# Shorter start-up for the first group: direct on-chip stacking of the delta parts and a split first injection

A Trainium2 kernel in raw Bass, reviewed for correctness before it was run.

## The reference

~~~python
import numpy as np
import jax
import jax.numpy as jnp
def _softmax(x, axis=-1):
    return jax.nn.softmax(x, axis=axis)
def _gelu(x):
    return jax.nn.gelu(x, approximate=True)
def _silu(x):
    return jax.nn.silu(x)
def _sigmoid(x):
    return jax.nn.sigmoid(x)
def _layernorm(x, axis=-1, eps=1e-05):
    m = jnp.mean(x, axis=axis, keepdims=True)
    v = jnp.var(x, axis=axis, keepdims=True)
    return (x - m) / jnp.sqrt(v + eps)
def _scatter_add(tgt, idx, src, axis=0):
    return tgt.at[idx].add(src)
def _segment_sum(src, seg, n):
    return jax.ops.segment_sum(src, seg, n)
kernel_name = 'mk_audio_tower_d1_tok_audfeat256_r4_027551'
def setup_inputs(seed: int=0):
    np.random.seed(seed)
    _w = jnp.asarray
    def _rec_inputs():
        import jax
        import jax.numpy as jnp
        _rk = jax.random.key(seed)
        x = -0.000520686 + 1.00062 * jax.random.normal(jax.random.fold_in(_rk, 1), (128, 375, 64), jnp.float32)
        return x
    x = _rec_inputs()
    def _L0_tok_setup():
        import jax, jax.numpy as jnp
        import numpy as np
        BATCH = 2
        SEQ = 1024
        D_MODEL = 64
        N_STATE = 64
        DT_RANK = 1
        NUM_LAYERS = 3
        def _ssm_layer(x, A_log, Dp, W_dbc, W_dt, b_dt):
            A = -jnp.exp(A_log)
            dbc = jnp.einsum('ble,ce->blc', x, W_dbc)
            delta, Bm, Cm = jnp.split(dbc, [DT_RANK, DT_RANK + N_STATE], axis=-1)
            delta = jax.nn.softplus(jnp.einsum('blr,er->ble', delta, W_dt) + b_dt)
            dA = jnp.exp(delta[..., None] * A)
            dBx = (delta * x)[..., None] * Bm[:, :, None, :]
            def combine(c1, c2):
                a1, h1 = c1
                a2, h2 = c2
                return (a1 * a2, h1 * a2 + h2)
            _, hs = jax.lax.associative_scan(combine, (dA, dBx), axis=1)
            y = jnp.einsum('blen,bln->ble', hs, Cm)
            return y + Dp * x
        key = jax.random.key(seed)
        kx, kw1, kw2 = jax.random.split(key, 3)
        x = jax.random.normal(kx, (BATCH, SEQ, D_MODEL), dtype=jnp.float32)
        A_log = jnp.broadcast_to(jnp.log(jnp.arange(1, N_STATE + 1, dtype=jnp.float32)), (NUM_LAYERS, D_MODEL, N_STATE)).copy()
        D = jnp.ones((NUM_LAYERS, D_MODEL), dtype=jnp.float32)
        W_dbc = 0.02 * jax.random.normal(kw1, (NUM_LAYERS, DT_RANK + 2 * N_STATE, D_MODEL), dtype=jnp.float32)
        W_dt = 0.02 * jax.random.normal(kw2, (NUM_LAYERS, D_MODEL, DT_RANK), dtype=jnp.float32)
        b_dt = jnp.zeros((NUM_LAYERS, D_MODEL), dtype=jnp.float32)
        return {'x': x, 'A_log': A_log, 'D': D, 'W_dbc': W_dbc, 'W_dt': W_dt, 'b_dt': b_dt}
    _L0_tok_all = _L0_tok_setup()
    _L0_tok_in = {k: v for k, v in _L0_tok_all.items() if k in ('A_log', 'D', 'W_dbc', 'W_dt', 'b_dt')}
    del _L0_tok_all
    def _L0_attn_setup():
        import jax, jax.numpy as jnp
        import numpy as np
        B_SZ, L, H, P = (16, 256, 64, 64)
        DT_MIN, DT_MAX = (0.001, 0.1)
        def _binop(ei, ej):
            ai, bi = ei
            aj, bj = ej
            return (aj * ai, aj * bi + bj)
        key = jax.random.key(seed)
        ks = jax.random.split(key, 6)
        u = jax.random.normal(ks[0], (B_SZ, L, H), dtype=jnp.float32)
        Lambda_re = -0.5 * jnp.ones((P,), jnp.float32)
        Lambda_im = jnp.pi * jnp.arange(P, dtype=jnp.float32)
        Bp = jax.random.normal(ks[1], (P, H, 2), jnp.float32) / jnp.sqrt(2.0 * H)
        Cp = jax.random.normal(ks[2], (H, P, 2), jnp.float32) / jnp.sqrt(2.0 * P)
        D = jax.random.normal(ks[3], (H,), jnp.float32)
        log_step = jax.random.uniform(ks[4], (P, 1), jnp.float32) * (jnp.log(DT_MAX) - jnp.log(DT_MIN)) + jnp.log(DT_MIN)
        return {'u': u, 'Lambda_re': Lambda_re, 'Lambda_im': Lambda_im, 'B': Bp, 'C': Cp, 'D': D, 'log_step': log_step}
    _L0_attn_all = _L0_attn_setup()
    _L0_attn_in = {k: v for k, v in _L0_attn_all.items() if k in ('Lambda_re', 'Lambda_im', 'B', 'C', 'D', 'log_step')}
    del _L0_attn_all
    def _L0_ffn_setup():
        import jax, jax.numpy as jnp
        import numpy as np
        B, K, D = (128, 16, 64)
        E = 32
        H = int(D * 0.25)
        key = jax.random.key(seed)
        ks = jax.random.split(key, 7)
        d_rs = D ** (-0.5)
        h_rs = H ** (-0.5)
        x = jax.random.normal(ks[0], (B, K, D), dtype=jnp.float32)
        router_w = jax.random.uniform(ks[1], (E, D), jnp.float32, -d_rs, d_rs)
        router_b = jax.random.uniform(ks[2], (E,), jnp.float32, -d_rs, d_rs)
        W1 = jax.random.uniform(ks[3], (E, D, H), jnp.float32, -h_rs, h_rs)
        b1 = jax.random.uniform(ks[4], (E, H), jnp.float32, -h_rs, h_rs)
        W2 = jax.random.uniform(ks[5], (E, H, D), jnp.float32, -d_rs, d_rs)
        b2 = jax.random.uniform(ks[6], (E, D), jnp.float32, -d_rs, d_rs)
        return {'x': x, 'router_w': router_w, 'router_b': router_b, 'W1': W1, 'b1': b1, 'W2': W2, 'b2': b2}
    _L0_ffn_all = _L0_ffn_setup()
    _L0_ffn_in = {k: v for k, v in _L0_ffn_all.items() if k in ('router_w', 'router_b', 'W1', 'b1', 'W2', 'b2')}
    del _L0_ffn_all
    return {'x': x, 'L0_tok_A_log': _L0_tok_in['A_log'], 'L0_tok_D': _L0_tok_in['D'], 'L0_tok_W_dbc': _L0_tok_in['W_dbc'], 'L0_tok_W_dt': _L0_tok_in['W_dt'], 'L0_tok_b_dt': _L0_tok_in['b_dt'], 'L0_attn_Lambda_re': _L0_attn_in['Lambda_re'], 'L0_attn_Lambda_im': _L0_attn_in['Lambda_im'], 'L0_attn_B': _L0_attn_in['B'], 'L0_attn_C': _L0_attn_in['C'], 'L0_attn_D': _L0_attn_in['D'], 'L0_attn_log_step': _L0_attn_in['log_step'], 'L0_ffn_router_w': _L0_ffn_in['router_w'], 'L0_ffn_router_b': _L0_ffn_in['router_b'], 'L0_ffn_W1': _L0_ffn_in['W1'], 'L0_ffn_b1': _L0_ffn_in['b1'], 'L0_ffn_W2': _L0_ffn_in['W2'], 'L0_ffn_b2': _L0_ffn_in['b2']}
def reference(x, L0_tok_A_log, L0_tok_D, L0_tok_W_dbc, L0_tok_W_dt, L0_tok_b_dt, L0_attn_Lambda_re, L0_attn_Lambda_im, L0_attn_B, L0_attn_C, L0_attn_D, L0_attn_log_step, L0_ffn_router_w, L0_ffn_router_b, L0_ffn_W1, L0_ffn_b1, L0_ffn_W2, L0_ffn_b2):
    import jax
    import jax.numpy as jnp
    def _L0_tok_ref(x, A_log, D, W_dbc, W_dt, b_dt):
        import jax, jax.numpy as jnp
        import numpy as np
        BATCH = 2
        SEQ = 1024
        D_MODEL = 64
        N_STATE = 64
        DT_RANK = 1
        NUM_LAYERS = 3
        def _ssm_layer(x, A_log, Dp, W_dbc, W_dt, b_dt):
            A = -jnp.exp(A_log)
            dbc = jnp.einsum('ble,ce->blc', x, W_dbc)
            delta, Bm, Cm = jnp.split(dbc, [DT_RANK, DT_RANK + N_STATE], axis=-1)
            delta = jax.nn.softplus(jnp.einsum('blr,er->ble', delta, W_dt) + b_dt)
            dA = jnp.exp(delta[..., None] * A)
            dBx = (delta * x)[..., None] * Bm[:, :, None, :]
            def combine(c1, c2):
                a1, h1 = c1
                a2, h2 = c2
                return (a1 * a2, h1 * a2 + h2)
            _, hs = jax.lax.associative_scan(combine, (dA, dBx), axis=1)
            y = jnp.einsum('blen,bln->ble', hs, Cm)
            return y + Dp * x
        for i in range(NUM_LAYERS):
            x = _ssm_layer(x, A_log[i], D[i], W_dbc[i], W_dt[i], b_dt[i])
            if i < NUM_LAYERS - 1:
                b, l, d = x.shape
                x = x[:, :l // 2 * 2].reshape(b, l // 2, 2, d).mean(axis=2)
        return x
    def _L0_attn_ref(u, Lambda_re, Lambda_im, B, C, D, log_step):
        import jax, jax.numpy as jnp
        import numpy as np
        B_SZ, L, H, P = (16, 256, 64, 64)
        DT_MIN, DT_MAX = (0.001, 0.1)
        def _binop(ei, ej):
            ai, bi = ei
            aj, bj = ej
            return (aj * ai, aj * bi + bj)
        Lambda = Lambda_re + 1j * Lambda_im
        B_tilde = B[..., 0] + 1j * B[..., 1]
        C_tilde = C[..., 0] + 1j * C[..., 1]
        Delta = jnp.exp(log_step[:, 0])
        Lambda_bar = jnp.exp(Lambda * Delta)
        B_bar = ((Lambda_bar - 1.0) / Lambda)[:, None] * B_tilde
        Bu = jnp.einsum('ph,blh->blp', B_bar, u.astype(B_bar.dtype))
        Lam = jnp.broadcast_to(Lambda_bar, Bu.shape)
        _, xs = jax.lax.associative_scan(_binop, (Lam, Bu), axis=1)
        ys = 2.0 * jnp.einsum('hp,blp->blh', C_tilde, xs).real
        return ys + D * u
    def _L0_ffn_ref(x, router_w, router_b, W1, b1, W2, b2):
        import jax, jax.numpy as jnp
        import numpy as np
        B, K, D = (128, 16, 64)
        E = 32
        H = int(D * 0.25)
        xf = x.reshape(-1, D)
        logits = xf @ router_w.T + router_b
        idx = jnp.argmax(logits, axis=-1)
        w1t = jnp.take(W1, idx, axis=0)
        h = jnp.einsum('nd,ndh->nh', xf, w1t) + jnp.take(b1, idx, axis=0)
        h = jax.nn.relu(h)
        w2t = jnp.take(W2, idx, axis=0)
        out = jnp.einsum('nh,nhd->nd', h, w2t) + jnp.take(b2, idx, axis=0)
        out = jax.nn.relu(out)
        return out.reshape(x.shape)
    h = _L0_tok_ref(x, L0_tok_A_log, L0_tok_D, L0_tok_W_dbc, L0_tok_W_dt, L0_tok_b_dt)
    h = h + _L0_attn_ref(_layernorm(h, axis=-1), L0_attn_Lambda_re, L0_attn_Lambda_im, L0_attn_B, L0_attn_C, L0_attn_D, L0_attn_log_step)
    h = h + _L0_ffn_ref(_layernorm(h, axis=-1), L0_ffn_router_w, L0_ffn_router_b, L0_ffn_W1, L0_ffn_b1, L0_ffn_W2, L0_ffn_b2)
    return h
_drawn_inputs = setup_inputs
def setup_inputs(seed=0):
    import zlib
    import numpy as np
    out = dict(_drawn_inputs(seed))
    spreads = {'L0_tok_D': (1.0, 0.2), 'L0_tok_b_dt': (0.0, 0.37), 'L0_attn_Lambda_re': (-0.5, 0.6)}
    factors = {'L0_tok_A_log': 11.594, 'L0_tok_W_dt': 49.625, 'L0_ffn_b1': 3.786}
    for name, (base, spread) in spreads.items():
        noise = np.random.default_rng([zlib.crc32(name.encode()), seed]).standard_normal(out[name].shape)
        drawn = base * np.exp(spread * noise) if base else spread * noise
        out[name] = jnp.asarray(drawn.astype(out[name].dtype))
    for name, factor in factors.items():
        out[name] = (out[name] * factor).astype(out[name].dtype)
    return out
~~~

## The kernel before

This version passed the check below.

Parts that the change does not touch are left out, as marked.

~~~python
import concourse.bass as bass
from concourse import mybir
from contextlib import ExitStack
FP32 = mybir.dt.float32
BF16 = mybir.dt.bfloat16
ALU = mybir.AluOpType
ACT = mybir.ActivationFunctionType
D = 64
NS = 64
P = 128
LAYERS = 3
LENGTHS = (372, 186, 93)
W0 = 372
PAIR = 2 * W0
BANK = 512
PAIRS = D // 2
TILES_G = 4
TPAIRS = PAIRS // TILES_G
EPT = D // TILES_G
SLOTS = 3
CHUNK = 2
CHUNKS = PAIRS // CHUNK
HALVES = 2
PRODS = CHUNKS // HALVES
RING = 4
PARTS = 3
QR = P // TILES_G
TB = 16
CG = 4
KB = 6
FILLS = KB // 2
COLS_Z = KB * CG * TB
T3 = LENGTHS[2]
SEQS = W0 // T3
TOK = 124
NTOK = W0 // TOK
E_FFN, H_FFN = 32, 16
EXP_PER_TILE = P // H_FFN
TILES = E_FFN // EXP_PER_TILE
COLD = -1e30
TWO_PI = 6.283185307179586
# ... lines 42 to 44 left out
ROUND = 12582912.0
PI_LO = 3.1415925
EXPS_ON_JOINT_TABLE = 6
def known_below(n, limit):
    return isinstance(n, int) and n < limit
def tower(nc, io, hs, out_dram, n_batch):
# ... lines 51 to 59 left out
    with ctx:
        def sb(name, shape, dt=FP32):
            return ctx.enter_context(nc.sbuf_tensor(name, shape, dt))
        def ps(name, n):
            return ctx.enter_context(nc.psum_tensor(name, [P, n], FP32))
        def sem(name):
            return ctx.enter_context(nc.semaphore(name))
# ... lines 67 to 94 left out
        db = [ps(f"decay{i}", 2 * BANK) for i in range(SLOTS)]
        zb = ps("z_bank", BANK)
        prep = ps("prep_bank", BANK)
        dx_d = [nc.dram_tensor(f"dx_rows{i}", (P, W0), FP32, kind="Internal").ap() for i in range(2)]
        parts_d = nc.dram_tensor("delta_parts", (PARTS, P, W0), BF16, kind="Internal").ap()
        y_d = nc.dram_tensor("y_rows", (KB, TB, 2 * CG, D), FP32, kind="Internal").ap()
        s_first, s_const, s_cast, s_dout, s_zero = sem("first_constants_loaded"), sem("constants_loaded"), sem("spread_cast"), sem("d_out_ready"), sem("zeros_set")
        s_aexp, s_aneg = sem("a_exp"), sem("a_neg_ready")
        s_x0, s_x, s_xP = sem("first_x_loaded"), sem("x_loaded"), sem("x_reloaded")
        s_item, s_read = sem("item_written"), sem("item_read")
        s_abs, s_w, s_one, s_ln = sem("abs_done"), sem("w_done"), sem("one_done"), sem("ln_done")
        s_delta, s_dx, s_neg = sem("delta_summed"), sem("dx_done"), sem("neg_eye_ready")
        s_hi, s_rest, s_mid, s_rest2, s_lo = (sem("delta_hi"), sem("rest_summed"), sem("delta_mid"),
                                              sem("rest_of_rest_summed"), sem("delta_lo"))
        s_dxd, s_pd, s_stk = sem("dx_stored"), sem("parts_stored"), sem("stack_loaded")
        s_bc = [sem(f"broadcast{i}_loaded") for i in range(RING)]
        s_arg, s_dec, s_scan, s_u = sem("decay_args"), sem("decay_done"), sem("scan_done"), sem("u_done")
        s_z, s_zev = sem("z_written"), sem("z_read")
        s_diag, s_yT, s_Y, s_post, s_store = (sem("y_rows_stored"), sem("yT_loaded"), sem("Y_written"),
                                              sem("y_out_done"), sem("h_stored"))
        chunks = groups[-1]
        h3 = z_flat[0]
        w1, w2 = u[0][:, 0:TILES * P], u[0][:, TILES * P:TILES * (P + D)]
        b_re, b_im, c_re, c_im, center_w, mean_w, s5_diag = [
            u[0][:, TILES * (P + D) + i * P:TILES * (P + D) + (i + 1) * P] for i in range(7)]
        expand_f, b2 = u[1][:, 0:TILES * P], u[1][:, 1024:1152]
        rw, rb, rev = u[1][:, 1152:1216], u[1][0:1, 1216:1408], u[1][:, 1408:1600]
        ones_row, b1, eps = u[1][0:1, 1600:1728], u[1][:, 1728:1728 + TILES], u[1][:, 1740:1741]
        q = [u[2][:, i * W0:(i + 1) * W0] for i in range(4)]
        re, nim = [u[2][:, i * W0:(i + 1) * W0] for i in (4, 5)]
        fin, hot = u[2][:, 6 * W0:7 * W0], u[2][:, 7 * W0:8 * W0]
# ... lines 126 to 141 left out
        DEC = tables[:, 0:W0]
# ... lines 143 to 150 left out
        A = {n: sem("A_" + n) for n in ("xc", "sq", "var", "log", "rstd", "u", "bu", "du", "prod", "w", "z", "qpool", "qdve", "turned", "y", "h")}
        B = {n: sem("B_" + n) for n in ("xc", "sq", "var", "log", "rstd", "u", "logits", "pick", "coldT", "copied",
                                        "hid", "relu", "down", "fin", "out")}
        N_WEIGHTS, N_SMALL = 15, 2
# ... lines 155 to 168 left out
        FIRST_STEPS, OTHER_STEPS = (0, 1), (2, 3, None, *range(chunks - 2, chunks + 4))
        block = ctx.enter_context(nc.Block())
        N_FIRST, N_CONST = 3, 8
# ... lines 172 to 198 left out
        LAST = (LAYERS - 1, groups[-1] - 1)
        BEFORE_LAST = (LAYERS - 1, groups[-1] - 2)
        @block.sync
        def _(sp):
            def load_x(at, buf):
                l, g = at
                n = G(at)
                if not known_below(n, 2):
                    sp.wait_ge(s_read, 3 * (n - 1))
                if l:
                    sp.wait_ge(s_store, 16 * (gbase[l - 1] + 2 * g + 2))
                sp.dma_start(xT[buf][:, :], source(at)).then_inc(s_x if n else s_x0, 16)
            def store_dx(at, buf):
                sp.wait_ge(s_dx, G(at) + 1)
                sp.dma_start(dx_d[buf], dx[:, :]).then_inc(s_dxd, 16)
            def store_parts(at):
                sp.wait_ge(s_lo, G(at) + 1)
                sp.dma_start(parts_d.rearrange("c p t -> p c t"), parts[:, :, :]).then_inc(s_pd, 16)
            def load_stack(at, buf):
                n = G(at)
                sp.wait_ge(s_pd, 16 * (n + 1))
                src = parts_d.rearrange("c (r q) t -> (c r) q t", q=TILES_G)
                sp.dma_start(stk[buf][0:PARTS * QR, :, :], src).then_inc(s_stk, 16)
            def broadcast(at, buf, c):
                n = G(at)
                prod, half = divmod(c, HALVES)
                if c == 0:
                    sp.wait_ge(s_dxd, 16 * (n + 1))
                if not known_below(n, 1) or prod >= RING:
                    sp.wait_ge(s_scan, PAIRS * n + CHUNK * (c + 1 - HALVES * RING))
                rows = dx_d[buf].rearrange("(b c e) t -> b c (e t)", b=2, e=2 * CHUNK)
                for b in range(2):
                    src = rows[b, c:c + 1, :].broadcast_to([NS, CHUNK * PAIR])
                    dst = u[prod % RING][b:P:2, half * CHUNK * PAIR:(half + 1) * CHUNK * PAIR]
                    sp.dma_start(dst, src).then_inc(s_bc[prod % RING], 16)
            def diagonal(at, buf, t):
                n = G(at)
                if t == 0:
                    sp.wait_ge(s_zev, FILLS * TILES_G * (n + 1))
                src = z_sb[buf][t:P:TB, :, t, :]
                dst = y_d.rearrange("k t j e -> t j k e")[t]
                sp.dma_start(dst, src).then_inc(s_diag, 16)
            def load_yT(at):
                n = G(at)
                sp.wait_ge(s_diag, 16 * TB * (n + 1))
                sp.dma_start(yT[:, :, :], y_d.rearrange("k t (g b) e -> (t g) k (b e)", b=2)).then_inc(s_yT, 16)
            def reload_x(at):
                n = G(at)
                if not known_below(n, 1):
                    sp.wait_ge(s_post, n)
                sp.dma_start(xP[:, :], source(at)).then_inc(s_xP, 16)
            def store_h(at):
                l, g = at
                n = W0 // 2 if pair_mean[l] else W0
                sp.wait_ge(s_post, G(at) + 1)
                sp.dma_start(hs[l][:, bass.ds(g * n, n)], y_out[:, 0:n]).then_inc(s_store, 16)
            def body(half, turn, here, prev, before, after):
                for c in range(CHUNKS):
                    broadcast(here, half, c)
                    if c == 0:
                        store_parts(here)
                    if c == 2:
                        load_stack(here, half)
                    if c == 4 and after and after != (0, 1):
                        load_x(after, 1 - half)
                    if c == 7 and before:
                        store_h(before)
                    if c == 8 and prev:
                        reload_x(prev)
                    if 10 <= c < 15 and prev:
                        for t in range((0, 3, 7, 10, 13)[c - 10], (3, 7, 10, 13, 16)[c - 10]):
                            diagonal(prev, 1 - half, t)
                    if c == 13 and after:
                        store_dx(after, 1 - half)
                    if c == 15 and prev:
                        load_yT(prev)
            first = (0, 0)
            sp.dma_start(s5c, io["s5c"]).then_inc(m_small, 16)
            sp.dma_start(times, io["times"]).then_inc(m_small, 16)
# ... lines 278 to 281 left out
            for dst, src in ((wB, io["wB"]), (wC, io["wC"]), (a_log, io["a_log"]), (d_diag, io["d_diag"])):
                sp.dma_start(dst[:, :, :], src.rearrange("l p m -> p l m")).then_inc(s_const, 16)
            sp.dma_start(own[:, :], io["own"]).then_inc(s_const, 16)
            sp.dma_start(tmap[:, :], io["tmap"]).then_inc(s_const, 16)
# ... lines 286 to 292 left out
            for dst, name in ((center_w, "center_w"), (mean_w, "mean_w"), (b_re, "b_re"), (b_im, "b_im"), (s5_diag, "s5_diag"),
                              (c_re, "c_re"), (c_im, "c_im"), (rw, "rw"), (rb, "rb"), (rev, "rev"), (expand_f, "expand"),
                              (b2, "b2"), (b1, "b1"), (w1, "w1"), (w2, "w2")):
                sp.dma_start(dst, io[name]).then_inc(m_load, 16)
            first, last = 2, chunks - 2
            sp.wait_ge(s_diag, 16 * TB * G(LAST))
# ... lines 299 to 306 left out
            store_h(LAST)
            sp.wait_ge(s_store, 16 * gbase[LAYERS])
            sp.dma_start(h3[:, last * W0:chunks * W0], hs[-1][:, last * W0:]).then_inc(m_h3[2], 16)
            with sp.Fori(0, chunks) as c:
                sp.wait_ge(B["fin"], c + 1)
                sp.dma_start(out_dram[:, bass.ds(c * W0, W0)], fin).then_inc(B["out"], 16)
            sp.wait_ge(B["out"], 16 * chunks)
        @block.tensor
        def _(pe):
            pe.wait_ge(s_first, 16 * N_FIRST)
            pe.wait_ge(s_zero, 5)
            def spread_delta(at, buf, turn, p):
                l, _ = at
                n = G(at)
                T = LENGTHS[l]
                if p == 0:
                    pe.wait_ge(s_stk, 16 * (n + 1))
                if p >= SLOTS or not known_below(n, 1):
                    pe.wait_ge(s_scan, PAIRS * n + p - SLOTS + 1)
                q, i = divmod(p, TPAIRS)
                slot = pair_slot(turn, p).rearrange("p (e s t) -> p e s t", e=2, t=T)
                src = stk[buf][0:PARTS * QR, :, :].rearrange("p r (s t) -> p r s t", t=T)
                for e in range(2):
                    er = 2 * i + e
                    nc.tensor.matmul(slot[:, e, :, 1:], spread[0:PARTS * QR, TILES_G * q + er // TILES_G, :],
                                     src[:, er % TILES_G, :, 1:], start=True, stop=True).then_inc(s_arg, 1)
            def fill(at, buf, q, i, bank):
                n = G(at)
                f = FILLS * (TILES_G * n + q) + i
                if i == 0:
                    pe.wait_ge(s_scan, PAIRS * n + TPAIRS * (q + 1))
                    if q == 0:
# ... lines 339 to 341 left out
                for kk in range(2):
                    for g in range(CG):
                        t0 = TB * (CG * (2 * i + kk) + g)
                        h = hT[q % 2][:, t0:t0 + EPT * W0].rearrange("p (e t) -> p e t", t=W0)[:, :, 0:TB]
                        last = nc.tensor.matmul(bank[TB * 2 * g:TB * 2 * (g + 1), kk * EPT * TB:(kk + 1) * EPT * TB],
                                                Cst[buf][:, CG * (2 * i + kk) + g, :, :], h,
                                                start=True, stop=True, tile_position=(0, 2 * TB * g))
                last.then_inc(s_z, 1)
            def keep_busy(at, buf, q):
                if q or not known_below(G(at), 1):
                    pe.wait_ge(s_zev, FILLS * (TILES_G * G(at) + q))
                for _ in range(3):
                    nc.tensor.matmul(zb[:, 0:W0], spread[0:PARTS * QR, 0, :], stk[buf][0:PARTS * QR, 0, :],
                                     start=True, stop=True)
            def keep_busy_in_prep(at, buf, before):
                pe.wait_ge(s_post, G(before) + 1)
                for _ in range(3):
                    nc.tensor.matmul(prep[:, 0:W0], spread[0:PARTS * QR, 0, :], stk[buf][0:PARTS * QR, 0, :],
                                     start=True, stop=True)
            def item(at, buf, i):
                l, _ = at
                n = G(at)
# ... lines 364 to 369 left out
                elif i == 1:
                    pe.wait_ge(s_lo, n + 1)
                else:
                    pe.wait_ge(s_read, 3 * n + 2)
# ... lines 374 to 390 left out
            def take_off(at, i):
                n = G(at)
                if i == 0:
                    pe.wait_ge(s_hi, n + 1)
                    pe.wait_ge(s_dx, n + 1)
                else:
                    pe.wait_ge(s_mid, n + 1)
                nc.tensor.matmul(prep[:, 0:W0], eye[:, :], delta[:, :], start=True, stop=False)
                for j in range(i + 1):
                    last = nc.tensor.matmul(prep[:, 0:W0], neg_eye[:, :], parts[:, j, :], start=False, stop=(j == i))
                last.then_inc((s_rest, s_rest2)[i], 1)
            def times_D(at, after):
                l, _ = at
# ... lines 404 to 410 left out
                else:
                    nc.tensor.matmul(prep[:, 0:W0], d_diag[:, l, :], xP[:, :], start=True, stop=False)
            def to_channels(at, part):
                l, _ = at
                n = G(at)
# ... lines 416 to 423 left out
                if part == 2:
                    last.then_inc(s_Y, 1)
            def body(half, turn, here, prev, before, after):
                for p in range(PAIRS):
                    spread_delta(here, half, turn, p)
# ... lines 429 to 461 left out
            def last_fill(i):
                fill(LAST, 1, TILES_G - 1, i, last_fills[i])
            def mm(dst, wt, src, start=True, stop=True):
                return nc.tensor.matmul(dst, wt, src, start=start, stop=stop)
            def center(s, c, dst):
                if s is A:
                    if not known_below(c, 1):
                        pe.wait_ge(A["prod"], 4 * c)
                    if isinstance(c, int) and c in (0, 2, chunks - 2):
                        pe.wait_ge(m_h3[(0, 2, chunks - 2).index(c)], 16)
                else:
                    pe.wait_ge(A["h"], c + 1)
                    if not known_below(c, 1):
                        pe.wait_ge(B["pick"], 5 * c - 3)
                mm(dst, center_w, chunk(c)).then_inc(s["xc"], 1)
            def variance(s, c, dst, sq):
                pe.wait_ge(s["sq"], c + 1)
                if s is B and not known_below(c, 1):
                    pe.wait_ge(B["copied"], 2 * c)
                mm(dst, mean_w, sq).then_inc(s["var"], 1)
            def drive(c):
                pe.wait_ge(A["u"], c + 1)
# ... lines 484 to 493 left out
            def route(half, c):
# ... lines 495 to 497 left out
                for j in range(NTOK):
                    last = mm(bank_xb[0:TOK, n * j:n * (j + 1)], uB[half][:, TOK * j:TOK * (j + 1)], rw,
                              start=False, stop=(j == NTOK - 1))
                last.then_inc(B["logits"], 1)
            def turn(c):
                pe.wait_ge(B["pick"], 5 * c + 5)
                for j in range(NTOK):
                    last = nc.tensor.transpose(bank_vb[:, TOK * j:TOK * (j + 1)],
                                               cold_rows[0:TOK, P * j:P * (j + 1)], eye[0:TOK, 0:TOK])
                last.then_inc(B["coldT"], 1)
            def up(half, c, k):
                if k or not known_below(c, 1):
# ... lines 510 to 516 left out
                for b in range(2):
                    at = slice(D * b, D * b + E_FFN)
                    last = nc.tensor.matmul(bank_h[b], expand[at, k, :], coldT[at, :],
                                            start=False, stop=True, tile_position=(D * b, 0))
                last.then_inc(B["hid"], 1)
            def open_o(c):
                pe.wait_ge(B["copied"], 2 * c + 2)
# ... lines 524 to 526 left out
            def down(c, k):
                pe.wait_ge(B["relu"], 2 * (TILES * c + k + 1))
                for b in range(2):
                    last = nc.tensor.matmul(bank_o[D * b:D * (b + 1), :], w2[:, D * k:D * (k + 1)], hid[k % 2][b],
                                            start=False, stop=(k == TILES - 1), tile_position=(0, D * b))
                last.then_inc(B["down"], 1)
            def step(half, i):
                a, y, b, e = [stage(i, lag) for lag in range(4)]
# ... lines 535 to 573 left out
            pe.wait_ge(m_set, 3)
            pe.wait_ge(s_scan, PAIRS * gbase[LAYERS])
            mix_steps(pe, FIRST_STEPS, step)
            times_D(LAST, None)
            for i in range(3):
                to_channels(LAST, i)
            pe.wait_ge(s_zev, FILLS * TILES_G * gbase[LAYERS])
            pe.wait_ge(s_post, gbase[LAYERS])
            pe.wait_ge(m_expand, 1)
            mix_steps(pe, OTHER_STEPS, step)
        @block.scalar
        def _(act):
# ... lines 586 to 595 left out
            def decay(at, turn, p):
                l, g = at
                T = LENGTHS[l]
# ... lines 599 to 604 left out
                for e in range(2):
# ... lines 606 to 609 left out
                    last = nc.scalar.activation(bank, bank, ACT.Exp, scale=a_neg[:, l, c:c + 1])
                last.then_inc(s_dec, 1)
            def read_z(at, buf, q, i, bank):
                n = G(at)
                act.wait_ge(s_z, FILLS * (TILES_G * n + q) + i + 1)
                if q == 0 and i == 0 and not known_below(n, 2):
                    act.wait_ge(s_diag, 16 * TB * (n - 1))
                src = bank.rearrange("p (k e t) -> p k t e", k=2, e=EPT)
                nc.scalar.copy(z_sb[buf][:, 2 * i:2 * i + 2, :, q * EPT:(q + 1) * EPT], src).then_inc(s_zev, 1)
            def absolute(at):
                l, _ = at
# ... lines 621 to 623 left out
            def positive(at):
# ... lines 625 to 628 left out
                nc.scalar.activation(t_relu[:, :], prep[:, 0:W0], ACT.Relu, scale=sc, bias=bi).then_inc(s_read, 1)
            def take_B(at, buf):
                n = G(at)
                act.wait_ge(s_item, 3 * n + 2)
                if not known_below(n, 2):
                    act.wait_ge(s_u, PRODS * (n - 1))
                nc.scalar.copy(Bt[buf][:, :], prep[:, 0:W0]).then_inc(s_read, 1)
            def take_C(at, buf, b):
                n = G(at)
                if b == 0:
                    act.wait_ge(s_item, 3 * n + 3)
                    if not known_below(n, 2):
                        act.wait_ge(s_z, FILLS * TILES_G * (n - 1))
                ins = nc.scalar.activation(Cst[buf][:, :, b, :], prep[:, 0:COLS_Z].rearrange("p (k t) -> p k t", t=TB),
                                           ACT.Identity, scale=own[:, b:b + 1])
                if b == 1:
                    ins.then_inc(s_read, 1)
            def decayed(at):
                act.wait_ge(s_abs, G(at) + 1)
                if not known_below(G(at), 1):
                    act.wait_ge(s_delta, G(at))
                nc.scalar.activation(t_w[:, :], t_abs[:, :], ACT.Exp, scale=-1.0).then_inc(s_w, 1)
            def one_plus(at):
                act.wait_ge(s_w, G(at) + 1)
                nc.scalar.activation(t_one[:, :], t_w[:, :], ACT.Identity, scale=-1.0, bias=minus[:, 0:1]).then_inc(s_one, 1)
            def logarithm(at):
                act.wait_ge(s_w, G(at) + 1)
                nc.scalar.activation(t_ln[:, :], t_w[:, :], ACT.Ln, bias=1.0).then_inc(s_ln, 1)
            def high(at):
                n = G(at)
                act.wait_ge(s_delta, n + 1)
                if not known_below(n, 1):
                    act.wait_ge(s_pd, 16 * n)
                nc.scalar.copy(delta[:, :], prep[:, 0:W0])
                nc.scalar.copy(parts[:, 0, :], prep[:, 0:W0]).then_inc(s_hi, 1)
            def middle(at):
                act.wait_ge(s_rest, G(at) + 1)
                nc.scalar.copy(parts[:, 1, :], prep[:, 0:W0]).then_inc(s_mid, 1)
            def low(at):
                act.wait_ge(s_rest2, G(at) + 1)
                nc.scalar.copy(parts[:, 2, :], prep[:, 0:W0]).then_inc(s_lo, 1)
            def post(at):
                l, _ = at
                n = G(at)
                act.wait_ge(s_Y, n + 1)
                if not known_below(n, 1):
                    act.wait_ge(s_store, 16 * n)
                w = W0 // 2 if pair_mean[l] else W0
                nc.scalar.copy(y_out[:, 0:w], prep[:, 0:w]).then_inc(s_post, 1)
            def body(half, turn, here, prev, before, after):
                for p in range(PAIRS):
                    decay(here, turn, p)
# ... lines 681 to 707 left out
                        take_B(after, 1 - half)
                    if p in (19, 21):
                        take_C(after, 1 - half, (19, 21).index(p))
            first = (0, 0)
            absolute(first)
            positive(first)
            decayed(first)
            one_plus(first)
            logarithm(first)
            act.wait_ge(m_tab, 2)
            nc.scalar.activation(NSIN, red, ACT.Sin, scale=-1.0).then_inc(m_abig, 1)
            nc.scalar.activation(half_sin, red, ACT.Sin, scale=0.5).then_inc(m_abig, 1)
            nc.scalar.add_instruction(mybir.InstLoadActFuncSet(
                name=nc.get_next_instruction_name(), engine=mybir.EngineType.Activation, ins=[], outs=[],
                act_func_set_id=EXPS_ON_JOINT_TABLE))
            high(first)
            middle(first)
            low(first)
            act.wait_ge(s_const, 16 * N_CONST)
            take_B(first, 0)
            nc.scalar.activation(a_log[:, :, :], a_log[:, :, :], ACT.Exp).then_inc(s_aexp, 1)
            act.wait_ge(s_aexp, 1)
            nc.scalar.mul(a_neg[:, :, :], a_log[:, :, :], -1.0).then_inc(s_aneg, 1)
            for l in range(LAYERS):
                last = nc.scalar.mul(d_diag[:, l, :], d_diag[:, l, :], 0.5 if pair_mean[l] else 1.0)
            last.then_inc(s_dout, 1)
            take_C(first, 0, 0)
            take_C(first, 0, 1)
            act.wait_ge(s_aneg, 1)
            layer_bodies(act, body)
            def square(s, c, xc, sq):
                act.wait_ge(s["xc"], c + 1)
                nc.scalar.activation(sq, xc, ACT.Square).then_inc(s["sq"], 1)
            def inverse_std(s, c, src, log, dst):
                act.wait_ge(s["var"], c + 1)
                nc.scalar.activation(log, src, ACT.Ln, bias=eps).then_inc(s["log"], 1)
                act.wait_ge(s["log"], c + 1)
                nc.scalar.activation(dst, log, ACT.Exp, scale=-0.5).then_inc(s["rstd"], 1)
            def copy_cold(c):
                act.wait_ge(B["coldT"], c + 1)
# ... lines 748 to 755 left out
            def step(half, i):
# ... lines 757 to 765 left out
                if a is not None:
                    inverse_std(A, a, bank_v, lnA, rsA)
                if b is not None:
                    inverse_std(B, b, bank_vb[:, 0:W0], lnB, rsB)
                if known_below(i, 1):
                    for j in range(FILLS):
                        read_z(LAST, 1, TILES_G - 1, j, last_fills[j][:, :])
                if e is not None:
                    for k in range(1, TILES):
                        rectify(e, k)
            act.wait_ge(m_load, 16 * N_WEIGHTS)
            act.wait_ge(m_set, 3)
            mix_steps(act, FIRST_STEPS, step)
            nc.scalar.copy(expand, expand_f.rearrange("p (k m) -> p k m", m=P)).then_inc(m_expand, 1)
            post(LAST)
            act.wait_ge(s_pd, 16 * gbase[LAYERS])
            mix_steps(act, OTHER_STEPS, step)
        @block.vector
        def _(dve):
            tt = nc.vector.tensor_tensor
            nc.vector.memset(zero[:, :], 0.0).then_inc(s_zero, 1)
            nc.vector.memset(minus[:, :], -1.0).then_inc(s_zero, 1)
            nc.vector.memset(ones[:, :], 1.0).then_inc(s_neg, 1)
            nc.vector.memset(prep[:, :], 0.0).then_inc(s_zero, 1)
            for h in hT:
                nc.vector.memset(h[:, EPT * W0:EPT * W0 + TB], 0.0).then_inc(s_zero, 1)
            def scan(at, turn, p):
                n = G(at)
                q, i = divmod(p, TPAIRS)
                if i == 0 and (not known_below(n, 1) or q >= 2):
                    dve.wait_ge(s_z, FILLS * (TILES_G * n + q - 1))
                c, part = divmod(p, HALVES * CHUNK)
                if part == 0:
                    dve.wait_ge(s_u, PRODS * n + c + 1)
                dve.wait_ge(s_dec, PAIRS * n + p + 1)
                nc.vector.tensor_tensor_scan(hT[q % 2][:, i * PAIR:(i + 1) * PAIR], pair_slot(turn, p),
                                             u[c % RING][:, part * PAIR:(part + 1) * PAIR], 0.0,
                                             ALU.mult, ALU.add).then_inc(s_scan, 1)
            def times_x(at, buf):
                n = G(at)
                dve.wait_ge(s_hi, n + 1)
                dve.wait_ge(*x_is_loaded(n))
                if not known_below(n, 1):
                    dve.wait_ge(s_dxd, 16 * n)
                tt(dx[:, :], prep[:, 0:W0], xT[buf][:, :], ALU.mult).then_inc(s_dx, 1)
            def body(half, turn, here, prev, before, after):
                for p in range(PAIRS):
                    scan(here, turn, p)
                    if after and p == 9:
                        times_x(after, 1 - half)
# ... lines 816 to 825 left out
            dve.wait_ge(m_acol, 1)
            tt(cc(1), lre, cc(0), ALU.mult).then_inc(m_tab, 1)
            then(tt(cc(2), lim, cc(0), ALU.mult))
            def reduce_angle(a, k, out):
# ... lines 830 to 842 left out
            for i in range(2):
                src = hT[i][:, 0:EPT * P // 2].rearrange("p (r m) -> p r m", m=P)
                last = nc.vector.tensor_copy(spread[:, i * EPT // 2:(i + 1) * EPT // 2, :], src)
            last.then_inc(s_cast, 1)
            dve.wait_ge(s_cast, 1)
            times_x((0, 0), 0)
# ... lines 849 to 871 left out
            layer_bodies(dve, body)
            dve.wait_ge(s_scan, PAIRS * gbase[LAYERS])
            nc.vector.memset(ones_row, 1.0).then_inc(m_set, 1)
            nc.vector.memset(eps, 1e-5).then_inc(m_set, 1)
# ... lines 876 to 880 left out
            def scale(s, c, xc, rs, out):
# ... lines 882 to 885 left out
                elif not known_below(c, 2):
                    dve.wait_ge(B["hid"], TILES * (c - 1))
                tt(out, xc, rs, ALU.mult).then_inc(s["u"], 1)
            def add_output(c):
                dve.wait_ge(A["y"], c + 1)
                tt(chunk(c), chunk(c), bank_y, ALU.add).then_inc(A["h"], 1)
            def products(c):
                dve.wait_ge(A["bu"], c + 1)
                if not known_below(c, 1):
                    dve.wait_ge(A["w"], 2 * c)
                for i, (bank, table) in enumerate(((bank_v, T1R), (bank_x, T1I), (bank_v, T1I), (bank_x, T1R))):
                    tt(seqs(pr[i]), seqs(bank), every(table), ALU.mult).then_inc(A["prod"], 1)
            def pick(c):
                dve.wait_ge(B["logits"], c + 1)
# ... lines 900 to 908 left out
                dve.wait_ge(B["pick"], n + 1)
                tt(e3(eq), e3(bank_xb), over(top), ALU.is_equal).then_inc(B["pick"], 1)
                dve.wait_ge(B["pick"], n + 2)
                tt(score[0:TOK, :], eq[0:TOK, :], rev[0:TOK, :], ALU.mult).then_inc(B["pick"], 1)
                dve.wait_ge(B["pick"], n + 3)
                nc.vector.reduce_max(top2[0:TOK, :], e3(score), mybir.AxisListType.X).then_inc(B["pick"], 1)
                dve.wait_ge(B["pick"], n + 4)
                cold = cold_rows[0:TOK, :].rearrange("p (j e) -> p j e", e=D)[:, :, 0:E_FFN]
                tt(cold, e3(score), over(top2), ALU.not_equal).then_inc(B["pick"], 1)
            def scans(c):
                if not known_below(c, 1):
# ... lines 920 to 924 left out
            def turn_back(c):
                dve.wait_ge(A["z"], 2 * c + 2)
                if not known_below(c, 1):
                    dve.wait_ge(A["turned"], 2 * c)
                tt(seqs(q[2]), seqs(zi), every(NSIN), ALU.mult).then_inc(A["qdve"], 1)
                tt(seqs(q[3]), seqs(zi), every(COS), ALU.mult).then_inc(A["qdve"], 1)
            def finish(c):
                dve.wait_ge(B["down"], TILES * c + TILES)
# ... lines 933 to 946 left out
                if y is not None:
                    add_output(y)
                if a is not None:
                    products(a)
                if b is not None:
                    pick(b)
            dve.wait_ge(m_load, 16 * N_WEIGHTS)
            mix_steps(dve, FIRST_STEPS, step)
            mix_steps(dve, OTHER_STEPS, step)
        @block.gpsimd
        def _(pool):
            tt = nc.gpsimd.tensor_tensor
            def inject(at, buf, c):
                n = G(at)
                slot = c % RING
                pool.wait_ge(s_bc[slot], 32 * HALVES * (PRODS // RING * n + c // RING + 1))
                if c == 0:
                    pool.wait_ge(s_read, 3 * n + 2)
                here = u[slot][:, :].rearrange("p (e t) -> p e t", t=W0)
                tt(here, here, Bt[buf][:, :].unsqueeze(1).broadcast_to([P, 2 * HALVES * CHUNK, W0]), ALU.mult).then_inc(s_u, 1)
            def body(half, turn, here, prev, before, after):
                for c in range(PRODS):
                    inject(here, half, c)
            layer_bodies(pool, body)
            def seqs(t):
                return t.rearrange("p (s t) -> p s t", s=SEQS)
            def every(t):
                return t.unsqueeze(1).broadcast_to([P, SEQS, T3])
            def turn(c):
                pool.wait_ge(A["z"], 2 * c + 1)
                tt(seqs(q[0]), seqs(zr), every(COS), ALU.mult).then_inc(A["qpool"], 1)
                tt(seqs(q[1]), seqs(zr), every(NSIN), ALU.mult).then_inc(A["qpool"], 1)
                if not known_below(c, 1):
                    pool.wait_ge(A["y"], c)
                pool.wait_ge(A["qdve"], 2 * c + 1)
                pool.wait_ge(A["qpool"], 2 * c + 1)
                tt(re, q[0], q[2], ALU.add).then_inc(A["turned"], 1)
                pool.wait_ge(A["qdve"], 2 * c + 2)
                pool.wait_ge(A["qpool"], 2 * c + 2)
                tt(nim, q[1], q[3], ALU.subtract).then_inc(A["turned"], 1)
            def turn_drive(c):
                if not known_below(c, 1):
                    pool.wait_ge(A["z"], 2 * c)
                pool.wait_ge(A["prod"], 4 * c + 2)
                tt(wr, pr[0], pr[1], ALU.subtract).then_inc(A["w"], 1)
                pool.wait_ge(A["prod"], 4 * c + 4)
                tt(wi, pr[2], pr[3], ALU.add).then_inc(A["w"], 1)
            def step(half, i):
                a, y = [stage(i, lag) for lag in range(2)]
                if y is not None:
                    turn(y)
                if a is not None:
                    turn_drive(a)
            pool.wait_ge(m_tables, 1)
            mix_steps(pool, FIRST_STEPS, step)
            mix_steps(pool, OTHER_STEPS, step)
def _lay_out(x):
# ... lines 1004 to 1022 left out
    out["own"] = np.tile(np.eye(2, dtype=f), (NS, 1))
# ... lines 1024 to 1026 left out
    out["cols"] = np.tile(cols.reshape(2 * LAYERS, D).T, (2, 1))
    d_diag = np.zeros((LAYERS, P, P), f)
    d_diag[:, at, at] = np.tile(x["L0_tok_D"], (1, 2))
# ... lines 1030 to 1054 left out
    out["times"] = np.tile(np.arange(T3, dtype=f), (P, 1))
    out["rw"] = per_batch(x["L0_ffn_router_w"].T, by_b_out=True)[order]
    out["rb"] = np.tile(x["L0_ffn_router_b"], 2 * NTOK).reshape(1, -1)
    out["w1"] = np.tile(x["L0_ffn_W1"].transpose(1, 0, 2).reshape(D, TILES * P), (2, 1))
# ... lines 1059 to 1067 left out
    out["rev"] = np.tile(np.arange(E_FFN, 0, -1).astype(f), (P, 2 * NTOK))
    return {k: np.ascontiguousarray(v) for k, v in out.items()}
def build(nc, io, out_dram, n_batch):
    pairs = n_batch // 2
    hs = [nc.dram_tensor(f"h_after{l}", (P, pairs * LENGTHS[min(l + 1, LAYERS - 1)]), FP32, kind="Internal").ap()
          for l in range(LAYERS)]
    tower(nc, io, hs, out_dram, n_batch)
def kernel(**inputs):
# ... lines 1076 to 1081 left out
    io = {k[3:]: nc.dram_tensor(k, v.shape, FP32, kind="ExternalInput").ap() for k, v in arrays.items()}
    out = nc.dram_tensor("out_h", (P, n_batch // 2 * T3), FP32, kind="ExternalOutput").ap()
# ... lines 1084 to 1087 left out
~~~

## The change

The first group cannot hide its loads behind an earlier group, so its start-up path is shortened. The three bf16 parts of delta go from `parts` straight into `stk[0]` by SBUF-to-SBUF DMAs on the scalar queue, each issued as soon as its part is written, instead of through `parts_d`. The first broadcast chunk gets its own semaphore, and the first product with B is done in two halves, so that the first two scans start once half of `u[0]` is ready. Later groups keep the old path, with semaphore counts adjusted for the steps group 0 no longer takes.

~~~diff
--- before.py
+++ after.py
@@ -106,8 +106,9 @@
         s_delta, s_dx, s_neg = sem("delta_summed"), sem("dx_done"), sem("neg_eye_ready")
         s_hi, s_rest, s_mid, s_rest2, s_lo = (sem("delta_hi"), sem("rest_summed"), sem("delta_mid"),
                                               sem("rest_of_rest_summed"), sem("delta_lo"))
         s_dxd, s_pd, s_stk = sem("dx_stored"), sem("parts_stored"), sem("stack_loaded")
+        s_stk0, s_bc0, s_u0 = sem("first_stack_loaded"), sem("first_broadcast_loaded"), sem("first_half_of_u_done")
         s_bc = [sem(f"broadcast{i}_loaded") for i in range(RING)]
         s_arg, s_dec, s_scan, s_u = sem("decay_args"), sem("decay_done"), sem("scan_done"), sem("u_done")
         s_z, s_zev = sem("z_written"), sem("z_read")
         s_diag, s_yT, s_Y, s_post, s_store = (sem("y_rows_stored"), sem("yT_loaded"), sem("Y_written"),
@@ -215,9 +216,9 @@
                 sp.wait_ge(s_lo, G(at) + 1)
                 sp.dma_start(parts_d.rearrange("c p t -> p c t"), parts[:, :, :]).then_inc(s_pd, 16)
             def load_stack(at, buf):
                 n = G(at)
-                sp.wait_ge(s_pd, 16 * (n + 1))
+                sp.wait_ge(s_pd, 16 * n)
                 src = parts_d.rearrange("c (r q) t -> (c r) q t", q=TILES_G)
                 sp.dma_start(stk[buf][0:PARTS * QR, :, :], src).then_inc(s_stk, 16)
             def broadcast(at, buf, c):
                 n = G(at)
@@ -229,9 +230,9 @@
                 rows = dx_d[buf].rearrange("(b c e) t -> b c (e t)", b=2, e=2 * CHUNK)
                 for b in range(2):
                     src = rows[b, c:c + 1, :].broadcast_to([NS, CHUNK * PAIR])
                     dst = u[prod % RING][b:P:2, half * CHUNK * PAIR:(half + 1) * CHUNK * PAIR]
-                    sp.dma_start(dst, src).then_inc(s_bc[prod % RING], 16)
+                    sp.dma_start(dst, src).then_inc(s_bc[prod % RING] if n or c else s_bc0, 16)
             def diagonal(at, buf, t):
                 n = G(at)
                 if t == 0:
                     sp.wait_ge(s_zev, FILLS * TILES_G * (n + 1))
@@ -254,11 +255,11 @@
                 sp.dma_start(hs[l][:, bass.ds(g * n, n)], y_out[:, 0:n]).then_inc(s_store, 16)
             def body(half, turn, here, prev, before, after):
                 for c in range(CHUNKS):
                     broadcast(here, half, c)
-                    if c == 0:
+                    if c == 0 and prev:
                         store_parts(here)
-                    if c == 2:
+                    if c == 2 and prev:
                         load_stack(here, half)
                     if c == 4 and after and after != (0, 1):
                         load_x(after, 1 - half)
                     if c == 7 and before:
@@ -319,9 +320,9 @@
                 l, _ = at
                 n = G(at)
                 T = LENGTHS[l]
                 if p == 0:
-                    pe.wait_ge(s_stk, 16 * (n + 1))
+                    pe.wait_ge(*((s_stk, 16 * n) if n else (s_stk0, 16 * PARTS * TILES_G)))
                 if p >= SLOTS or not known_below(n, 1):
                     pe.wait_ge(s_scan, PAIRS * n + p - SLOTS + 1)
                 q, i = divmod(p, TPAIRS)
                 slot = pair_slot(turn, p).rearrange("p (e s t) -> p e s t", e=2, t=T)
@@ -656,10 +657,12 @@
                 nc.scalar.activation(t_ln[:, :], t_w[:, :], ACT.Ln, bias=1.0).then_inc(s_ln, 1)
             def high(at):
                 n = G(at)
                 act.wait_ge(s_delta, n + 1)
-                if not known_below(n, 1):
-                    act.wait_ge(s_pd, 16 * n)
+                if n == 1:
+                    act.wait_ge(s_stk0, 16 * PARTS * TILES_G)
+                elif n:
+                    act.wait_ge(s_pd, 16 * (n - 1))
                 nc.scalar.copy(delta[:, :], prep[:, 0:W0])
                 nc.scalar.copy(parts[:, 0, :], prep[:, 0:W0]).then_inc(s_hi, 1)
             def middle(at):
                 act.wait_ge(s_rest, G(at) + 1)
@@ -719,11 +722,18 @@
             nc.scalar.activation(half_sin, red, ACT.Sin, scale=0.5).then_inc(m_abig, 1)
             nc.scalar.add_instruction(mybir.InstLoadActFuncSet(
                 name=nc.get_next_instruction_name(), engine=mybir.EngineType.Activation, ins=[], outs=[],
                 act_func_set_id=EXPS_ON_JOINT_TABLE))
+            def stack_part(c, written):
+                act.wait_ge(written, 1)
+                for i in range(TILES_G):
+                    act.dma_start(stk[0][QR * c:QR * (c + 1), i, :], parts[i:P:TILES_G, c, :]).then_inc(s_stk0, 16)
             high(first)
+            stack_part(0, s_hi)
             middle(first)
+            stack_part(1, s_mid)
             low(first)
+            stack_part(2, s_lo)
             act.wait_ge(s_const, 16 * N_CONST)
             take_B(first, 0)
             nc.scalar.activation(a_log[:, :, :], a_log[:, :, :], ACT.Exp).then_inc(s_aexp, 1)
             act.wait_ge(s_aexp, 1)
@@ -777,9 +787,9 @@
             act.wait_ge(m_set, 3)
             mix_steps(act, FIRST_STEPS, step)
             nc.scalar.copy(expand, expand_f.rearrange("p (k m) -> p k m", m=P)).then_inc(m_expand, 1)
             post(LAST)
-            act.wait_ge(s_pd, 16 * gbase[LAYERS])
+            act.wait_ge(s_pd, 16 * (gbase[LAYERS] - 1))
             mix_steps(act, OTHER_STEPS, step)
         @block.vector
         def _(dve):
             tt = nc.vector.tensor_tensor
@@ -794,9 +804,11 @@
                 q, i = divmod(p, TPAIRS)
                 if i == 0 and (not known_below(n, 1) or q >= 2):
                     dve.wait_ge(s_z, FILLS * (TILES_G * n + q - 1))
                 c, part = divmod(p, HALVES * CHUNK)
-                if part == 0:
+                if n == 0 and p == 0:
+                    dve.wait_ge(s_u0, 1)
+                elif part == 0 or n == 0 and p == CHUNK:
                     dve.wait_ge(s_u, PRODS * n + c + 1)
                 dve.wait_ge(s_dec, PAIRS * n + p + 1)
                 nc.vector.tensor_tensor_scan(hT[q % 2][:, i * PAIR:(i + 1) * PAIR], pair_slot(turn, p),
                                              u[c % RING][:, part * PAIR:(part + 1) * PAIR], 0.0,
@@ -958,13 +970,23 @@
             tt = nc.gpsimd.tensor_tensor
             def inject(at, buf, c):
                 n = G(at)
                 slot = c % RING
-                pool.wait_ge(s_bc[slot], 32 * HALVES * (PRODS // RING * n + c // RING + 1))
+                here = u[slot][:, :].rearrange("p (e t) -> p e t", t=W0)
+                def times_B(first, last):
+                    part = here[:, first:last, :]
+                    return tt(part, part, Bt[buf][:, :].unsqueeze(1).broadcast_to([P, last - first, W0]), ALU.mult)
+                landed = 32 * HALVES * (PRODS // RING * n + c // RING + 1) - (32 if slot == 0 else 0)
                 if c == 0:
                     pool.wait_ge(s_read, 3 * n + 2)
-                here = u[slot][:, :].rearrange("p (e t) -> p e t", t=W0)
-                tt(here, here, Bt[buf][:, :].unsqueeze(1).broadcast_to([P, 2 * HALVES * CHUNK, W0]), ALU.mult).then_inc(s_u, 1)
+                if n == 0 and c == 0:
+                    pool.wait_ge(s_bc0, 32)
+                    times_B(0, 2 * CHUNK).then_inc(s_u0, 1)
+                    pool.wait_ge(s_bc[slot], landed)
+                    times_B(2 * CHUNK, 4 * CHUNK).then_inc(s_u, 1)
+                else:
+                    pool.wait_ge(s_bc[slot], landed)
+                    times_B(0, 4 * CHUNK).then_inc(s_u, 1)
             def body(half, turn, here, prev, before, after):
                 for c in range(PRODS):
                     inject(here, half, c)
             layer_bodies(pool, body)
~~~

## The check

The check is the build for the chip, then a run in the instruction-level simulator with its race detector on. The run must end, and the outputs must be finite and agree with the reference within bounds. The ways it can end:

A. it passes
B. a data race: two accesses to the same memory (SBUF, PSUM or DRAM) that nothing orders, a PSUM bank conflict among them
C. a semaphore race: a wait that different increments can meet, or an increment or clear that is not ordered with a wait and can change what the wait sees
D. deadlock or hang: instructions wait on each other for ever, whether the build finds the cycle, the simulator stops, or the run times out
E. NaN or inf turns up in an output or on the way
F. wrong values: finite, but they differ from the reference by more than the check allows
G. a read of memory that was never written or still holds another tile's data, or an access out of bounds
H. the build refuses the kernel: no space, an operand or instruction that the hardware rules do not allow, or a check of the builder such as low-precision accumulation
I. the chip stops the program with an error

## The review, before the run

**Stack layout.** The old path gives `stk[32c + r, q, t] = parts[4r + q, c, t]` through `"c (r q) t -> (c r) q t"`. The new DMA writes `stk[0][QR*c:QR*(c+1), i, :]` from `parts[i:P:TILES_G, c, :]`, which is the same map. Both sides are 32 x 372 bf16. Stepped partition slices already occur in `z_sb[buf][t:P:TB, :, t, :]`. Safe.

**`s_stk0`.** Twelve DMAs add 16 each, 192 in all. Both waits ask for `16 * PARTS * TILES_G` = 192, so no partial value is used. Each DMA follows a wait on `s_hi`, `s_mid` or `s_lo`, so ScalarE's write has completed. `high` for n = 1 waits for 192 before it overwrites `parts`. Safe.

**`s_pd`, `s_stk`.** Group 0 no longer stores or loads. After group n there are n stores, so `load_stack` at 16n, PE at 16n, `high` at 16(n-1) and the tail at 16 * (groups - 1) all agree. The reuse of `stk[0]` by group 2 is still behind `s_lo`, hence behind PE's group-0 reads.

**Symbolic n.** The old code already uses `s_x if n else s_x0` and `after != (0, 1)` with the same `n` and `after`; `layer_bodies` loops with Python's `range`, so they are plain values here, and truthiness and comparison with an int behave. `high` for n = 1 runs from the first body, where `after` is the literal `(0, 1)`.

**`u[0]` data, group 0.** The first half is columns 0:1488, four rows of 372, matching `CHUNK * PAIR`. Scans 0 and 1 read only those columns, behind `s_u0`. Scan 2 waits for `s_u` >= 1. Chunk 8 overwrites only the first half, after scans 0 and 1. No bytes overlap.

**`s_bc[0]` counts.** Chunk 0 now goes to `s_bc0`, so slot 0 is short by 32 for good. For n = 0, c = 0, `landed` is 64 - 32 = 32. For c = 4 it is 96 (chunks 1, 8, 9), and for n = 1, c = 0 it is 160. The totals are right.

**`s_bc[0]` order, the least trusted place.** GpSimd's second-half wait in group 0 is `s_bc[0] >= 32`, meant for the two DMAs of chunk 1. The next increments of that semaphore come from chunk 8. Its gate is `sp.wait_ge(s_scan, PAIRS * n + CHUNK * (c + 1 - HALVES * RING))`, which is `s_scan >= 2`.

Before the change, scan 0 waited for `s_u >= 1`. That put chunk 1's landing and GpSimd's wait ahead of every scan, and so ahead of chunk 8.

Now scans 0 and 1 need only `s_u0` (chunk 0), `s_dec` and what feeds the two (`s_arg`, `s_stk0` among others). None of these depends on chunk 1. After `s_u0` is raised, scans 0 and 1 can finish and SP can issue chunk 8 while GpSimd still stands before `s_bc[0] >= 32`.

Four DMAs, two of chunk 1 and two of chunk 8, each adding 16, can then meet a threshold of 32. SP's issue order does not help. The Trainium skill's page "DMA: Bandwidth & Descriptors" says that DMAs in flight on one semaphore can fill each other's count, and that issue order on a queue does not order completion.

In a likely timeline chunk 1 lands while GpSimd multiplies the first half, so values would come out right. A detector that follows happens-before order would still see chunk 8's increments as unordered with chunk 1's and with the wait. Chunk 9 is safe: it needs `s_scan >= 4`, and scan 2 waits for `s_u`. Later groups are safe because the `part == 0` wait covers the whole slot.

**Deadlock, numerics.** No new cycle: the new ScalarE waits are on its own earlier copies and DMAs, and what the other engines newly wait for (`s_stk0`, `s_bc0`, `s_u0`) needs nothing behind those waits. The arithmetic is unchanged.

Chances: A 27, B 5, C 59, D 2, E 1, F 1, G 2, H 2, I 1.

Forecast: C.

## The result

The version failed with a semaphore race.

~~~text
SemaphoreRace: SP (I-87) increments semaphore 130:broadcast0_loaded from 32 to 48 and is not ordered after Pool (I-69980)'s wait for it >= 32, which can be met by SP (I-72) (incremented it to 16), SP (I-73) (incremented it to 32) and also by SP (I-73) (incremented it to 32) and this update: on hardware the wait may pass after either.
~~~

## The repair

A later version passed the same check. Against the failing version:

~~~diff
--- before.py
+++ after.py
@@ -101,19 +101,20 @@
         s_first, s_const, s_cast, s_dout, s_zero = sem("first_constants_loaded"), sem("constants_loaded"), sem("spread_cast"), sem("d_out_ready"), sem("zeros_set")
         s_aexp, s_aneg = sem("a_exp"), sem("a_neg_ready")
         s_x0, s_x, s_xP = sem("first_x_loaded"), sem("x_loaded"), sem("x_reloaded")
         s_item, s_read = sem("item_written"), sem("item_read")
         s_abs, s_w, s_one, s_ln = sem("abs_done"), sem("w_done"), sem("one_done"), sem("ln_done")
         s_delta, s_dx, s_neg = sem("delta_summed"), sem("dx_done"), sem("neg_eye_ready")
         s_hi, s_rest, s_mid, s_rest2, s_lo = (sem("delta_hi"), sem("rest_summed"), sem("delta_mid"),
                                               sem("rest_of_rest_summed"), sem("delta_lo"))
         s_dxd, s_pd, s_stk = sem("dx_stored"), sem("parts_stored"), sem("stack_loaded")
-        s_stk0, s_bc0, s_u0 = sem("first_stack_loaded"), sem("first_broadcast_loaded"), sem("first_half_of_u_done")
+        s_stk0, s_u0 = sem("first_stack_loaded"), sem("first_half_of_u_done")
+        s_bc0 = [sem(f"first_broadcast{i}_loaded") for i in range(HALVES)]
         s_bc = [sem(f"broadcast{i}_loaded") for i in range(RING)]
         s_arg, s_dec, s_scan, s_u = sem("decay_args"), sem("decay_done"), sem("scan_done"), sem("u_done")
         s_z, s_zev = sem("z_written"), sem("z_read")
         s_diag, s_yT, s_Y, s_post, s_store = (sem("y_rows_stored"), sem("yT_loaded"), sem("Y_written"),
                                               sem("y_out_done"), sem("h_stored"))
         chunks = groups[-1]
         h3 = z_flat[0]
         w1, w2 = u[0][:, 0:TILES * P], u[0][:, TILES * P:TILES * (P + D)]
         b_re, b_im, c_re, c_im, center_w, mean_w, s5_diag = [
@@ -225,19 +226,19 @@
                 prod, half = divmod(c, HALVES)
                 if c == 0:
                     sp.wait_ge(s_dxd, 16 * (n + 1))
                 if not known_below(n, 1) or prod >= RING:
                     sp.wait_ge(s_scan, PAIRS * n + CHUNK * (c + 1 - HALVES * RING))
                 rows = dx_d[buf].rearrange("(b c e) t -> b c (e t)", b=2, e=2 * CHUNK)
                 for b in range(2):
                     src = rows[b, c:c + 1, :].broadcast_to([NS, CHUNK * PAIR])
                     dst = u[prod % RING][b:P:2, half * CHUNK * PAIR:(half + 1) * CHUNK * PAIR]
-                    sp.dma_start(dst, src).then_inc(s_bc[prod % RING] if n or c else s_bc0, 16)
+                    sp.dma_start(dst, src).then_inc(s_bc[prod % RING] if n or c >= HALVES else s_bc0[c], 16)
             def diagonal(at, buf, t):
                 n = G(at)
                 if t == 0:
                     sp.wait_ge(s_zev, FILLS * TILES_G * (n + 1))
                 src = z_sb[buf][t:P:TB, :, t, :]
                 dst = y_d.rearrange("k t j e -> t j k e")[t]
                 sp.dma_start(dst, src).then_inc(s_diag, 16)
             def load_yT(at):
                 n = G(at)
@@ -969,25 +970,25 @@
         def _(pool):
             tt = nc.gpsimd.tensor_tensor
             def inject(at, buf, c):
                 n = G(at)
                 slot = c % RING
                 here = u[slot][:, :].rearrange("p (e t) -> p e t", t=W0)
                 def times_B(first, last):
                     part = here[:, first:last, :]
                     return tt(part, part, Bt[buf][:, :].unsqueeze(1).broadcast_to([P, last - first, W0]), ALU.mult)
-                landed = 32 * HALVES * (PRODS // RING * n + c // RING + 1) - (32 if slot == 0 else 0)
+                landed = 32 * HALVES * (PRODS // RING * n + c // RING + 1) - (32 * HALVES if slot == 0 else 0)
                 if c == 0:
                     pool.wait_ge(s_read, 3 * n + 2)
                 if n == 0 and c == 0:
-                    pool.wait_ge(s_bc0, 32)
+                    pool.wait_ge(s_bc0[0], 32)
                     times_B(0, 2 * CHUNK).then_inc(s_u0, 1)
-                    pool.wait_ge(s_bc[slot], landed)
+                    pool.wait_ge(s_bc0[1], 32)
                     times_B(2 * CHUNK, 4 * CHUNK).then_inc(s_u, 1)
                 else:
                     pool.wait_ge(s_bc[slot], landed)
                     times_B(0, 4 * CHUNK).then_inc(s_u, 1)
             def body(half, turn, here, prev, before, after):
                 for c in range(PRODS):
                     inject(here, half, c)
             layer_bodies(pool, body)
             def seqs(t):
~~~

## Which parts matter

Each of these was run through the same check:

- only the part of the repair at lines 978 to 978 (from `landed = 32 * HALVES * (PRODS // RING * n + c // RING + 1) - (32 if sl`) of the failing version: failed with a data race ("RaceCondition: Single-core race (core 0) / READ(u0) without proper synchronization with prior op WRITE(u0) that updates broadcast0_loaded to 16, but this READ only waited on broadcast0_loaded >= 0. The prior op is SDMA packets on HWDGE queue of SP (qSPDynamicHW) engines 0,1,2,3,4,5,6,7,8,9,10,11,12,13,14,15 (#18 on engine 0). / Prior Instruction I-72 :  SP DMACopy out=[dt.float32@u0_set+1488:[[5952, 64], [1, 1488]]] in=[dt.float32@dx_rows0_set+1488:[[0, 64], [1, 1488]]] queue=qSPDynamicHW mode=Copy oob_is_err=True cce_op=AluOpType.bypass single_packet=Fa")
- the repair without its part at lines 978 to 978 (from `landed = 32 * HALVES * (PRODS // RING * n + c // RING + 1) - (32 if sl`) of the failing version: deadlocked ("DeadlockException: Deadlock detected! / simulate(): machine quiescent with 56 timeline(s) still parked — deadlock: /   core 0 I-114: parked on SemWait { wait: SyncWait { sync_type: semaphore, id: 137, ant_name: Some("scan_done"), wait_mode: sem_ge_imm, wait_value: Some(18), wait_reg: None }, receive_overhead_ns: 0 }")

## Why

**The fault.** Three lines of the change cause it together.

- `sp.dma_start(dst, src).then_inc(s_bc[prod % RING] if n or c else s_bc0, 16)` moves only chunk 0 of group 0 to its own semaphore. Chunk 1 still counts on `s_bc[0]`, as chunk 8 does, because both have `prod % RING` equal to 0.
- `pool.wait_ge(s_bc[slot], landed)` before the second `times_B` waits for 64 - 32 = 32, meant as the two DMAs of chunk 1.
- `dve.wait_ge(s_u0, 1)` replaces the wait on `s_u` for scan 0.

Chunk 8 is gated by `PAIRS * n + CHUNK * (c + 1 - HALVES * RING)`, which is 2 * (8 + 1 - 8) = 2. It needs scans 0 and 1. In the old code scan 0 needed `s_u >= 1`, so GpSimd had passed its wait for the whole slot before any scan ended. In the new code scans 0 and 1 need, of the broadcast chunks, chunk 0 alone. SP can therefore issue chunk 8 while GpSimd has yet to pass its wait for chunk 1.

**The message.** I-72 and I-73 are chunk 1. The first part run prints I-72 with its output at element 1488 of `u0`, where the second half begins. They take `broadcast0_loaded` to 16 and 32. The third increment in SP's order, from 32 to 48, is the first DMA of chunk 8, I-87. Each adds 16, so I-73 and I-87 can together reach 32 without I-72. That is the second way of meeting the wait that the tool names.

**The repair.** Chunk 1 gets a semaphore of its own through `s_bc0[c]` for `c < HALVES`, and the second half waits with `pool.wait_ge(s_bc0[1], 32)`. That semaphore receives exactly two increments of 16 in the whole kernel, so no other update can meet the wait. This cures the fault: the wait now proves that chunk 1 has landed. Chunk 8 may still start early, but it writes the first half of the slot, after scans 0 and 1 have read it.

The new `landed` line rebalances the counts, and the part runs show its role.

- **Alone**, it makes the second-half wait 64 - 64 = 0, while chunk 1 still counts on `s_bc[0]`. The tool reports a read of `u0` that "only waited on broadcast0_loaded >= 0".
- **Left out**, `inject` with c = 4 waits for 128 - 32 = 96, but only chunks 8 and 9 have added to `s_bc[0]`, 64 in all. The next increments are in SP's code for chunk 0 of group 1, behind a wait for `s_scan` of 32 + 2 * (0 + 1 - 8) = 18. Scan 16 needs `s_u >= 5`, which GpSimd raises only after the wait it is stuck in. `s_scan` stays at 16, and the message shows the wait on `scan_done` for 18.

With the line in place, c = 4 asks for 64 and group 1's c = 0 for 128, both exact. Turning `s_bc0` into a list, and `s_bc0[0]` in the first wait, are bookkeeping.

**Not settled.** The new declaration, the producer line and the `s_bc0[1]` wait were not run apart from one another. Making SP wait for `s_u >= 1` before chunk 8 of group 0 should also order the two; not run. No run shows whether the failing version's values would have been right.

## On a chip

It could do harm on a chip: if the wait passes on increments of chunk 8 while a DMA of chunk 1 is late, GpSimd can multiply stale bytes in the second half of `u[0]`, and the late DMA can then overwrite that product with rows that were never multiplied by B. The Trainium skill's page "DMA: Bandwidth & Descriptors" reports stale reads on trn2 when DMAs in flight share a semaphore. How often the timing here would allow it is shown by nothing; by the code, chunk 8 follows a GpSimd product and two scans, which gives chunk 1 time to land first but does not ensure it.

## The review in hindsight

The review was right in letter and cause. The deciding step was to compute chunk 8's gate as `s_scan >= 2` and then ask what scans 0 and 1 still wait for: "None of these depends on chunk 1." That showed that replacing the `s_u` wait with `s_u0` had removed the only order between GpSimd's wait for chunk 1 and the next increments of `s_bc[0]`.

It checked the totals first (32, 96, 160) and found them right, but did not take that for safety. It also named the exact pair in the message, chunk 1 and chunk 8 against a threshold of 32. The runs contradict nothing in it.

## What to carry to other kernels

When a consumer's wait is split so that later work can start early, look for every order that the old wait gave as a side effect. Here the wait of scan 0 on `s_u` also kept chunk 8's increments behind GpSimd's wait for chunk 1.

For each wait on a counting semaphore, find the next increment after those it is meant for, and name what holds that increment back until those have landed or the wait has passed. Right totals do not show this. When increments move to another semaphore, shift every later threshold of the old one by the same amount: the part runs gave a wait for 0 one way and a deadlock the other.
